# A change to a kernel

A Trainium2 kernel in raw Bass. Each change is traced through the code before it is run; then its result is given, and at the end why.

## The inputs

From the reference program:

~~~python
kernel_name = 'mk_seq_postln_d1_jaxref_r4_957358'
_drawn_inputs = setup_inputs
def setup_inputs(seed: int=0):
    np.random.seed(seed)
    _w = jnp.asarray
    def _L0_attn_setup():
        import jax, jax.numpy as jnp
        import numpy as np
        N_HEAD = 16
        def _rope_cos_sin(T, D):
            half = D // 2
            i = jnp.arange(half, dtype=jnp.float32)
            alpha = 1.0 / 10000.0 ** (2.0 * i / D)
            ang = jnp.arange(T, dtype=jnp.float32)[:, None] * alpha
            return (jnp.cos(ang), jnp.sin(ang))
        def _apply_rope(t, cos, sin):
            half = t.shape[-1] // 2
            xr, xi = (t[..., :half], t[..., half:])
            return jnp.concatenate([xr * cos - xi * sin, xr * sin + xi * cos], axis=-1)
        key = jax.random.key(seed)
        ks = jax.random.split(key, 5)
        B, T, C = (4, 512, 256)
        s = 0.02
        x = jax.random.normal(ks[0], (B, T, C), jnp.float32)
        wq = jax.random.normal(ks[1], (C, C), jnp.float32) * s
        wk = jax.random.normal(ks[2], (C, C), jnp.float32) * s
        wv = jax.random.normal(ks[3], (C, C), jnp.float32) * s
        wp = jax.random.normal(ks[4], (C, C), jnp.float32) * s
        zb = jnp.zeros((C,), jnp.float32)
        return {'x': x, 'wq': wq, 'bq': zb, 'wk': wk, 'bk': zb, 'wv': wv, 'bv': zb, 'wp': wp, 'bp': zb}
    _L0_attn_in = _L0_attn_setup()
    def _L0_ffn_setup():
        import jax, jax.numpy as jnp
        import numpy as np
        TOP_K = 8
        NUM_EXPERTS = 32
        HIDDEN = 256
        EXPERT_DIM = 128
        key = jax.random.key(seed)
        k1, k2, k3, k4 = jax.random.split(key, 4)
        hidden_states = jax.random.normal(k1, (1, 512, HIDDEN), dtype=jnp.float32)
        gate_w = jax.random.normal(k2, (NUM_EXPERTS, HIDDEN), dtype=jnp.float32) * 0.02
        gate_up_w = jax.random.normal(k3, (NUM_EXPERTS, 2 * EXPERT_DIM, HIDDEN), dtype=jnp.float32) * 0.02
        down_w = jax.random.normal(k4, (NUM_EXPERTS, HIDDEN, EXPERT_DIM), dtype=jnp.float32) * 0.02
        return {'hidden_states': hidden_states, 'gate_w': gate_w, 'gate_up_w': gate_up_w, 'down_w': down_w}
    _L0_ffn_in = _L0_ffn_setup()
    _d = {'L0_attn_x': _L0_attn_in['x'], 'L0_attn_wq': _L0_attn_in['wq'], 'L0_attn_bq': _L0_attn_in['bq'], 'L0_attn_wk': _L0_attn_in['wk'], 'L0_attn_bk': _L0_attn_in['bk'], 'L0_attn_wv': _L0_attn_in['wv'], 'L0_attn_bv': _L0_attn_in['bv'], 'L0_attn_wp': _L0_attn_in['wp'], 'L0_attn_bp': _L0_attn_in['bp'], 'L0_ffn_gate_w': _L0_ffn_in['gate_w'], 'L0_ffn_gate_up_w': _L0_ffn_in['gate_up_w'], 'L0_ffn_down_w': _L0_ffn_in['down_w']}
    _x0 = _d['L0_attn_x']
    _d['L0_attn_x'] = jax.random.normal(jax.random.fold_in(jax.random.key(seed), 1), (16, 512, 256), dtype=_x0.dtype)
    del _x0
    return _d
def setup_inputs(seed=0):
    import zlib
    import numpy as np
    out = dict(_drawn_inputs(seed))
    spreads = {'L0_attn_bq': (0.0, 0.8),
     'L0_attn_bk': (0.0, 0.8),
     'L0_attn_bv': (0.0, 0.1),
     'L0_attn_bp': (0.0, 0.1)}
    factors = {'L0_attn_wq': 8.0,
     'L0_attn_wk': 8.0,
     'L0_attn_wv': 4.666,
     'L0_ffn_gate_w': 8.0,
     'L0_ffn_gate_up_w': 8.0,
     'L0_ffn_down_w': 8.0}
    for name, (base, spread) in spreads.items():
        noise = np.random.default_rng([zlib.crc32(name.encode()), seed]).standard_normal(out[name].shape)
        drawn = base * np.exp(spread * noise) if base else spread * noise
        out[name] = jnp.asarray(drawn.astype(out[name].dtype))
    for name, factor in factors.items():
        out[name] = (out[name] * factor).astype(out[name].dtype)
    return out
~~~

## The kernel

This version passes the check below. Parts that the changes do not touch are left out, as marked.

~~~python
from contextlib import ExitStack
import numpy as np
import concourse.bass as bass
import concourse.mybir as mybir
F32 = mybir.dt.float32
BF16 = mybir.dt.bfloat16
F16 = mybir.dt.float16
I32 = mybir.dt.int32
ALU = mybir.AluOpType
ACT = mybir.ActivationFunctionType
AX = mybir.AxisListType
P = 128
B, T, C = 16, 512, 256
H, D = 16, 16
E, F, TOPK = 32, 128, 8
NT = T // P
NC = C // P
NQ = H // 4
HALF = D // 2
EPS = 1e-5
# ... lines 21 to 23 left out
DV = D + 1
# ... lines 25 to 40 left out
SLOT_NORM = (20, 21, 22)
SLOT_X1 = (24, 25)
SLOT_SPLIT = 26
# ... lines 44 to 51 stand in the diff
LE = STEPS // NQ
PLACES = [(4, 0), (4, 2), (5, 0), (5, 2), (6, 0), (6, 2), (7, 0), (7, 2), (0, 0), (0, 2), (1, 0)]
MSLOT = {at: m for m, at in enumerate(PLACES)}
MHALF = 4
# ... lines 56 to 62 stand in the diff
NDUMMY = 32
NROW = [E * rs + NDUMMY * BLK for rs in RS]
MB = GMAX * T // BLK
NSLOT = [((hi - lo) * T * TOPK // BLK + E) // 2 for lo, hi in GROUPS]
SLOT0 = [sum(NSLOT[:g]) for g in range(NG + 1)]
# ... lines 68 to 94 stand in the diff
def table_of(i):
    return [g for g, (lo, hi) in enumerate(GROUPS) if hi == i]
# ... lines 97 to 103 stand in the diff
def prep_step(i, e):
    if e % LE != PREP_K:
# ... lines 106 to 110 left out
def odd_plan():
    bank, at = {}, [0]
# ... lines 113 to 118 left out
        for half in range(2):
# ... lines 120 to 125 left out
    for m, (k, place) in enumerate(PLACES):
        if k >= MHALF:
            take(0, "max", 1, m)
    for i in range(B + 2):
        for e in range(STEPS):
# ... lines 131 to 158 left out
            if prep_step(i, e):
# ... lines 160 to 163 left out
                if stage == 1 and p in (2, 3):
                    take(i, "fin", p - 2)
    return bank
ODD_BANK = odd_plan()
# ... lines 168 to 180 stand in the diff
        def sem(name):
            return ctx.enter_context(nc.semaphore(name))
        gu_hi = sb("gu_hi", [P, E, NC, 2, F], F16)
# ... lines 184 to 198 left out
        identh = sb("identh", [P, P], F16)
        maskq = sb("maskq", [P, P], BF16)
        maskk = sb("maskk", [P, P], BF16)
        before = sb("before", [P, P], BF16)
# ... lines 203 to 205 left out
        tcol, st2 = [tiny[:, 0:6], tiny[:, 40:46]], tiny[:, 6:12]
        mv2, ve2, rs2 = tiny[:, 12:16].rearrange("p (r k) -> p r k", r=2), tiny[:, 16:18], tiny[:, 18:20]
        sm, ve, rs, rinv, rc = tiny[:, 20:24], tiny[:, 24:28], tiny[:, 28:32], tiny[:, 32:34], tiny[:, 34:36]
        nb = tiny[:, 36:40]
        rcb = sb("rcb", [P, C])
        mhalf = sb("mhalf", [P, NT])
# ... lines 212 to 214 left out
        qs = sb("qs", [P, 3, 4, T], BF16)
        ks = sb("ks", [P, 3, 4, T], BF16)
        vx = sb("vx", [P, 2 * VW])
        pT = [sb("pT0", [P, 4, T]), sb("pT1", [P, 4, T - P])]
        work = sb("work", [P, 3 * T])
        xin = sb("xin", [P, NT, C])
        xTden = sb("xTden", [P, NC, T])
        ynum = sb("ynum", [P, NC, T])
        den = sb("den", [P, H * T // P])
        qf = sb("qf", [P, 2, T])
        pbuf = sb("pbuf", [P, 2, 3, T], BF16)
        yev = sb("yev", [P, T])
# ... lines 227 to 230 left out
        x1 = sb("x1", [P, NT, C])
        x1T = sb("x1T", [P, NC, T])
        eq = x1T[:, :, :].rearrange("p a t -> p (a t)")
# ... lines 234 to 241 left out
        le = lg
        val = lg2
# ... lines 244 to 257 stand in the diff
        mgu = prep[:, 3 * C + E:3 * C + 3 * E].rearrange("p (e m) -> p e m", e=E)
        mx2 = prep[:, 3 * C + 3 * E:3 * C + 3 * E + 4].rearrange("p (r m) -> p r m", r=2)
# ... lines 260 to 273 stand in the diff
        s_cst = sem("s_cst")
        s_wnat = sem("s_wnat")
        s_row = [sem("s_row0"), sem("s_row1")]
        s_drow = [sem("s_drow0"), sem("s_drow1")]
        s_set = sem("s_set")
# ... lines 279 to 291 left out
        s_st = sem("s_st"); s_exp = sem("s_exp"); s_pv = sem("s_pv"); s_yv = sem("s_yv")
        s_yw = sem("s_yw"); s_yd = sem("s_yd"); s_dn = sem("s_dn"); s_rw = sem("s_rw")
        s_xr = sem("s_xr"); s_yn = sem("s_yn"); s_yr = sem("s_yr"); s_prj = sem("s_prj")
        s_ln1 = sem("s_ln1"); s_rs1 = sem("s_rs1"); s_nb = sem("s_nb"); s_bmm = sem("s_bmm"); s_bias = sem("s_bias"); s_x1 = sem("s_x1"); s_x1s = sem("s_x1s")
        s_x1t = sem("s_x1t"); s_x1T = sem("s_x1T"); s_gt = sem("s_gt"); s_ve = sem("s_ve")
        s_rt = sem("s_rt"); s_le = sem("s_le"); s_rank = sem("s_rank"); s_val = sem("s_val"); s_idx = sem("s_idx"); s_w8 = sem("s_w8")
        s_scat = sem("s_scat"); s_tail = sem("s_tail")
        s_tcomp = sem("s_tcomp"); s_ttr = sem("s_ttr"); s_tab = sem("s_tab")
        s_hi = sem("s_hi"); s_lo = sem("s_lo")
        s_xs = [sem(f"s_xs{k}") for k in range(NXR)]
# ... lines 302 to 316 stand in the diff
                eng.wait_ge(s, value)
        def has(i, lo, hi):
            return lo <= i <= hi
# ... lines 320 to 332 left out
        def along(v, n):
            return v.rearrange("p (m o) -> p m o", o=1).to_broadcast([P, v.shape[1], n])
# ... lines 335 to 339 left out
        class Table:
            def __init__(self, eng, row, top):
                self.eng, self.row, self.top = eng, row, top
                self.regs = [eng.alloc_register(f"block_{row}_{k}") for k in range(NREG)]
# ... lines 344 to 351 stand in the diff
                self.eng.load(self.regs[0:count], tab[self.row:self.row + 1, n:n + count])
                for k in range(count):
                    self.values[n + k] = self.eng.snap(self.regs[k], min_val=0, max_val=self.top[g])
            def __call__(self, n):
                if n not in self.values:
                    self.load(n)
                return self.values[n]
        block = ctx.enter_context(nc.Block())
        @block.sync
        def _(sp):
            for dst, src in ((ident[:, :], ident_h), (cosT[:, :], cos_t), (sinT[:, :], sin_t)):
                sp.dma_start(dst, src).then_inc(s_cst, 16)
            for dst, src in ((bqc, bq), (bkc, bk)):
                for r in range(2):
                    sp.dma_start(dst[:, r:r + 1], src.rearrange("(h r j o) -> r h j o", h=H, r=2, o=1)[r]).then_inc(s_cst, 16)
            for kc in range(NC):
                sp.dma_start(bvc[:, kc:kc + 1], bv.rearrange("(n p o) -> n p o", p=P, o=1)[kc]).then_inc(s_cst, 16)
            sp.dma_start(bias[:, :], bp.rearrange("(o c) -> o c", o=1).to_broadcast([P, C])).then_inc(s_cst, 16)
# ... lines 370 to 375 stand in the diff
                                 src.rearrange("(h r j) c -> r h j c", h=H, r=2)[r]).then_inc(s_wnat, 16)
# ... lines 377 to 379 left out
            for e in range(2):
# ... lines 381 to 387 stand in the diff
                    wait(sp, s_qkw, 192 * (b + 1))
                wait(sp, s_st, 16 * (m - 2))
                for n, dst in enumerate((qs, ks)):
# ... lines 391 to 407 left out
            def reciprocals_in(b):
# ... lines 409 to 412 left out
                for c in range(NC):
                    src = rec_dram[b][8 * c:8 * c + 8, :].rearrange("h (o t) -> h o t", o=1).to_broadcast([8, D, T])
# ... lines 415 to 420 left out
            def write_parts(b, n):
                runs = (((0, 3, 0), (3, 2, 0), (5, 1, 0)), ((0, 3, 0), (3, 2, 1), (5, 1, 2)))[n]
                wait(sp, s_pp, 2 * b + n + 1)
                dst = parts_dram[b, n].rearrange("(p r a) t -> r p a t", r=2, a=6)
                for half in range(2):
                    for at, count, part in runs:
                        src = pbuf[:, half, part:part + count, :] if n == 0 else \
# ... lines 428 to 434 stand in the diff
                    wait(sp, s_tab, g + 1)
                if e % NREG == 0:
# ... lines 437 to 443 stand in the diff
                g = GROUP_OF[n // 2]
                if n == 2 * SLOT0[g]:
                    wait(sp, s_scat, 512 * GROUPS[g][1])
# ... lines 447 to 471 stand in the diff
                if e == SLOT_DEN:
# ... lines 473 to 489 left out
            for i in range(NB):
                nxt = has(i, 0, NB - 2)
                for e in range(STEPS):
# ... lines 493 to 499 left out
                            write_parts(i + 1, n)
# ... lines 501 to 506 stand in the diff
                i, e = NB + k // STEPS, k % STEPS
# ... lines 508 to 532 stand in the diff
                wait(pool, s_p1t, 2 * b)
                pool.dma_start(xin[:, :, :], x[b].rearrange("(n p) c -> p n c", p=P)).then_inc(s_xin, 16)
            def rsqrt(b):
                wait(pool, s_ln1, LN * b + LN)
                nc.gpsimd.tensor_scalar(ve[:, :], mv[:, :, 1], 1.0, EPS, ALU.mult, ALU.add).then_inc(s_ve, 1)
                wait(pool, s_ve, b + 1)
                nc.gpsimd.tensor_tensor(rs[:, :], ve[:, :], mhalf[:, :], ALU.pow).then_inc(s_rs1, 1)
            def store_x1(b):
                wait(pool, s_x1, NT * (b + 1))
                pool.dma_start(x1_dram[b].rearrange("(n p) c -> p n c", p=P), x1[:, :, :]).then_inc(s_x1s, 16)
# ... lines 543 to 594 stand in the diff
            class Odd:
# ... lines 596 to 748 left out
            expert = Table(pe, 0, [E - 1] * NG)
            def block_turn(n):
# ... lines 751 to 753 left out
                wait(pe, s_xs[r], 16 * (n // NXR + 1))
                if n < 2:
                    wait(pe, *odd.last[k])
                wait(pe, s_xe, n - 1)
                o = ps[:, k, :].bitcast(F16)
# ... lines 759 to 765 stand in the diff
                k = bank[s % 2]
# ... lines 767 to 769 left out
                    pe.wait_ge(s_slo, E)
# ... lines 771 to 777 stand in the diff
                        return w[:, bass.ds(e, 1), kc, m, :].rearrange("p o f -> p (o f)")
                    last = hilo(ps[:, k, a * BLK:(a + 1) * BLK],
# ... lines 780 to 782 left out
            def down(s, a):
# ... lines 784 to 786 left out
                if n == 0:
                    wait(pe, s_yv, NQ * NB)
                elif n == 2 * TWO_Y:
# ... lines 790 to 796 stand in the diff
                    h_hi, h_lo = (h[:, r, a * BLK + m * P:a * BLK + (m + 1) * P] for h in (hh, hl))
# ... lines 798 to 875 left out
        def _(act):
            def actv(o, i, f, **k):
                return nc.scalar.activation(o, i, f, **k)
# ... lines 879 to 952 left out
            def exp(i, g, k, a):
# ... lines 954 to 957 left out
                actv(pT[s % 2][:, h, 0:n], ps[:, BANK_ST + h, 0:n], ACT.Exp,
                     scale=float(1.0 / np.sqrt(np.float32(D)))).then_inc(s_exp, 1)
# ... lines 960 to 970 left out
            expert = Table(act, 0, [E - 1] * NG)
            def block_copy(n):
                if n >= 2 * S:
                    return
# ... lines 975 to 982 stand in the diff
                for a in range(2):
                    actv(hf[:, s % 2, a * BLK:(a + 1) * BLK], ps[:, BANK_G[s % 2], a * BLK:(a + 1) * BLK], ACT.Tanh,
                         scale=mgh[:, bass.ds(expert(2 * s + a), 1)]).then_inc(s_th, 1)
            def upper(s):
                wait(act, s_t2, s + 1)
                wait(act, s_d, 2 * (s - 1))
                actv(hh[:, s % 2, :], hf[:, s % 2, :], ACT.Copy).then_inc(s_hh, 1)
            def rows_copy(n):
# ... lines 991 to 998 stand in the diff
            part_copy(0, 0, 1)
# ... lines 1000 to 1059 left out
        def _(dve):
# ... lines 1061 to 1064 left out
            V.tensor_copy(maskq[:, :], x1[:, 0, 0:P]).then_inc(s_set, 1)
            V.tensor_copy(maskk[:, :], x1[:, 1, 0:P]).then_inc(s_set, 1)
            V.tensor_scalar(before[:, :], x1[:, 0, 0:P], 0.0, None, ALU.is_lt).then_inc(s_set, 1)
            V.memset(ones[:, :], 1.0).then_inc(s_set, 1)
# ... lines 1069 to 1074 stand in the diff
            for kc in range(NC):
                V.tensor_copy(x1[:, 2 + kc, 0:P], bvc[:, kc:kc + 1].to_broadcast([P, P])).then_inc(s_set, 1)
            dve.wait_ge(s_set, N_SET)
# ... lines 1078 to 1105 left out
                    V.tensor_reduce(rinv[:, :], ps[:, odd_bank("fin", 0), 0:C].rearrange("p (m f) -> p m f", m=NC), axis=AX.X,
                                    op=ALU.max).then_inc(s_mid, 1)
# ... lines 1108 to 1202 left out
            def router_weights(b):
                n = [WT * b]
                def step(ins):
                    n[0] += 1
                    ins.then_inc(s_w8, 1)
                    wait(dve, s_w8, n[0])
                wait(dve, s_le, b + 1)
# ... lines 1210 to 1228 stand in the diff
                    n[0] += 1
                    ins.then_inc(s_tcomp, 1)
                    wait(dve, s_tcomp, n[0])
# ... lines 1232 to 1241 left out
                elif part == 1:
                    for k in range(5):
                        src, dst = cum[k % 2], cum[1 - k % 2]
# ... lines 1245 to 1289 left out
            def times_up(s):
                wait(dve, s_u, s + 1)
                wait(dve, s_t1, s + 1)
                V.scalar_tensor_tensor(out=hf[:, s % 2, :], in0=hf[:, s % 2, :], scalar=0.125, in1=ps[:, BANK_U[s % 2], :],
                                       op0=ALU.mult, op1=ALU.mult).then_inc(s_t2, 1)
            def lower(s):
# ... lines 1296 to 1341 stand in the diff
            def divide(b, c):
                wait(dve, s_yd, 64 * (b + 1))
                V.tensor_tensor(ynum[:, c, :], ynum[:, c, :], xTden[:, c, :], ALU.mult).then_inc(s_yn, 1)
# ... lines 1345 to 1378 left out
            def end_of_batch(i, e):
# ... lines 1380 to 1392 left out
                    router_mask(i - 1)
# ... lines 1394 to 1401 stand in the diff
            for i in range(NB):
                for e in range(STEPS):
# ... lines 1404 to 1419 left out
                    if e > 0 and prep_step(i, e - 1):
# ... lines 1421 to 1440 stand in the diff
                if i <= NB + 1:
# ... lines 1442 to 1448 stand in the diff
    ang = np.arange(T, dtype=np.float32)[:, None] * alpha
    rows = np.tile(ang.T, (H, 1))
    cos_t, sin_t = np.cos(rows).astype(np.float32), np.sin(rows).astype(np.float32)
    r = np.arange(P)
# ... lines 1453 to 1462 stand in the diff
    import concourse.bacc as _bacc
    from concourse.bass_utils import run_bass_kernel_spmd as _run
# ... lines 1465 to 1472 left out
~~~

## The check

Each version is built for the chip and then run in the instruction-level simulator with its race detector on. The run must end, and the outputs must be finite and agree with the reference within bounds. A version can fail by a data race, a semaphore race, a deadlock, NaN or inf, wrong values, a read of memory that it has not written, or a refusal by the build. The simulator fills memory that was never written with NaN and refuses most reads of bytes that still belong to an earlier tile.

## Change 1, to the kernel above

~~~diff
--- before.py
+++ after.py
@@ -44,8 +44,7 @@
 SLOT_ROUTER = 26
 SLOT_RANK = 28
 SLOT_WEIGHTS = 29
-SLOT_MATCH = (10, 11, 18)
-SLOT_TABLE = 19
+SLOT_TABLE = 10
 SLOT_TABLE_OUT = 25
 SLOT_TAILS = 27
 STEPS = 32
@@ -56,7 +55,7 @@
 SPLIT, TURN, ROWS_K = (1, 2), (2, 2), 3
 PREP_K = 2
 BLK = 256
-GROUPS = ((0, 8), (8, 13), (13, 16))
+GROUPS = ((0, 12), (12, 16))
 NG = len(GROUPS)
 GMAX = max(hi - lo for lo, hi in GROUPS)
 RS = [(hi - lo) * T + BLK for lo, hi in GROUPS]
@@ -68,27 +67,33 @@
 S = SLOT0[-1]
 LAG = 2
 TWO_Y = 2 * STEPS
-COMBINE = ((SLOT0[1] + 4, SLOT0[2] + 2), (SLOT0[2] + 4, SLOT0[3] + 2), (SLOT0[3] + 4, SLOT0[3] + 16))
-NK = COMBINE[-1][1]
-NXR = 4
-NYG = 12
+RW = 2 * C + 2 * E + 16
+NJ = 4
+TILES = [(SLOT0[g + 1] + 5, SLOT0[g + 2] + 3) for g in range(NG - 1)] + [(S + 6, S + 10)]
+NK = TILES[-1][1]
+ADD_LAG = LAG + 1
+NXR = 14
+NXT = 4
+NYR = 6
 NACC = 4
 NREG = 8
 RT = 11
 VT = 7
-WT = 7
+WT = 4
 TPARTS = [-(-2 * n // P) for n in NSLOT]
 TB = [0]
 for parts in TPARTS:
     TB.append(TB[-1] + 13 + 9 * parts)
 def plan():
-    units_at = {}
-    for (lo, hi), (first, last) in zip(GROUPS, COMBINE):
-        units = list(range(lo * NT * TOPK, hi * NT * TOPK))
-        for k, n in enumerate(units):
-            units_at.setdefault(first + k * (last - first) // len(units), []).append(n)
-    return units_at
-UNITS_AT = plan()
+    tiles_at = {}
+    for (lo, hi), (first, last) in zip(GROUPS, TILES):
+        tiles = list(range(lo * NT, hi * NT))
+        for k, q in enumerate(tiles):
+            tiles_at.setdefault(first + k * (last - first) // len(tiles), []).append(q)
+    return tiles_at
+TILES_AT = plan()
+RA = [(hi - lo) * T + BLK for lo, hi in GROUPS]
+FILLS = [(g, j, n) for g in range(NG) for j in range(NJ) for n in range(RA[g] // (2 * P))]
 GROUP_OF = [g for g in range(NG) for _ in range(NSLOT[g])]
 def batch_group(b):
     return [g for g, (lo, hi) in enumerate(GROUPS) if lo <= b < hi][0]
@@ -97,7 +102,7 @@
 def y_bank(n):
     return (6, 7)[n % 2] if n // 2 >= TWO_Y else 7
 def y_on_vector(n):
-    return n % 2 == 1 and n // 2 + LAG < COMBINE[0][0]
+    return n % 2 == 1 and n // 2 + LAG < TILES[0][0]
 def max_group(i, e):
     n = NQ * i + e // LE + (2 if e % LE >= MHALF else 1)
     return n if n < NQ * B else None
@@ -168,13 +173,13 @@
 def odd_bank(*job):
     return ODD_BANK[job]
 def build(nc, x, wq, bq, wk, bk, wv, bv, wp, bp, gate_w, gate_up_w, down_w,
-          cos_t, sin_t, ident_h, mask_h, route_h, zeros_h, out, NB=B):
+          cos_t, sin_t, ident_h, mask_h, route_h, zeros_h, ids_h, out, NB=B):
     parts_dram = nc.dram_tensor("qk_parts", [B, 2, H * KS, T], BF16, kind="Internal").ap()
     att_dram = nc.dram_tensor("attention", [B, H, 2, D, T], F32, kind="Internal").ap()
     x1_dram = nc.dram_tensor("x1_scratch", [B, T, C], F32, kind="Internal").ap()
     rec_dram = nc.dram_tensor("reciprocals", [B, H, T], F32, kind="Internal").ap()
-    xsort = [nc.dram_tensor(f"x_sorted{k}", [NROW[k], 2 * C], F16, kind="Internal").ap() for k in range(NG)]
-    ysort = [nc.dram_tensor(f"y_sorted{k}", [NROW[k], C], I32, kind="Internal").ap() for k in range(NG)]
+    xsort = [nc.dram_tensor(f"x_sorted{k}", [NROW[k], RW // 2], I32, kind="Internal").ap() for k in range(NG)]
+    yacc = [[nc.dram_tensor(f"y_sum{k}_{j}", [RA[k], C], F32, kind="Internal").ap() for j in range(NJ)] for k in range(NG)]
     with ExitStack() as ctx:
         def sb(name, shape, dt=F32):
             return ctx.enter_context(nc.sbuf_tensor(name, shape, dt))
@@ -244,14 +249,19 @@
         pos8 = v8
         base = sb("base", [P, E])
         idx = sb("idx", [P, B, NT * TOPK], I32)
-        w8 = sb("w8", [P, B, NT * TOPK])
+        ids = sb("ids", [P, B * NT], I32)
+        zero = sb("zero", [P, 2 * C])
         cum = [eq[:, at:at + 16 + E] for at in (E * MB, E * MB + 16 + E)]
         nbk = eq[:, E * MB + 2 * (16 + E):E * MB + 2 * (16 + E) + E]
         cnt = lg2[:, 0, :]
         ind = lg2[:, 1, :]
         tab = sb("tab", [3, 2 * S], I32)
         ztab = sb("ztab", [1, NG, E], I32)
-        xhl = sb("xhl", [P, NT, 2 * C], F16)
+        xhl = sb("xhl", [P, NT, RW], F16)
+        xhl_words = xhl[:, :, :].rearrange("p t c -> p (t c)")
+        xhl_w = xhl_words.bitcast(F32).rearrange("p (t c) -> p t c", t=NT)[:, :, C:C + E]
+        xhl_rows = xhl_words.bitcast(I32).rearrange("p (t c) -> p t c", t=NT)
+        xhl_id = xhl_rows[:, :, C + E]
         prep = sb("prep", [P, 3 * C + 3 * E + 8])
         mxd, rinvb, rwide = (prep[:, k * C:(k + 1) * C] for k in range(3))
         mm = prep[:, 3 * C:3 * C + E]
@@ -260,14 +270,27 @@
         rcp = prep[:, 3 * C + 3 * E + 4:3 * C + 3 * E + 8].rearrange("p (r m) -> p r m", r=2)
         wv_nat, wp_nat = (pT[0][:, k, :].rearrange("p (m c) -> p m c", m=2) for k in range(2))
         gate_nat = pT[1][0:E, 0, 0:C]
-        xnat = qs[:, 0:2, :, :].rearrange("p r h t -> p (r h t)").bitcast(F16).rearrange("p (r m c) -> p r m c", r=NXR, m=2)
-        acc = qs[:, 2, :, :].rearrange("p h t -> p (h t)").bitcast(F32).rearrange("p (r c) -> p r c", r=NACC)
-        yg = ks[:, :, :, :].rearrange("p r h t -> p (r h t)").bitcast(F32).rearrange("p (r c) -> p r c", r=NYG)
-        xT = pT[0][:, :, :].rearrange("p h t -> p (h t)").bitcast(F16).rearrange("p (r k t) -> p r k t", r=NXR, k=2 * NC)
+        row_homes = [(qs[:, :, :, :].rearrange("p r h t -> p (r h t)"), 5), (ks[:, :, :, :].rearrange("p r h t -> p (r h t)"), 5),
+                     (pT[1][:, :, :].rearrange("p h t -> p (h t)"), 2), (pbuf[:, :, :, :].rearrange("p r a t -> p (r a t)"), 2)]
+        def row_views(dt, width):
+            return [home.bitcast(dt)[:, k * 2 * width:(k + 1) * 2 * width].rearrange("p (m c) -> p m c", m=2)
+                    for home, count in row_homes for k in range(count)]
+        xnat = row_views(F16, RW)
+        xw = [v[:, :, C:C + E] for v in row_views(F32, RW // 2)]
+        xrows = row_views(I32, RW // 2)
+        xid = [v[:, :, C + E:C + E + 1] for v in xrows]
+        xT = pT[0][:, :, :].rearrange("p h t -> p (h t)").bitcast(F16).rearrange("p (r k t) -> p r k t", r=NXT, k=2 * NC)
         hf = vx[:, 0:2 * T].rearrange("p (r t) -> p r t", r=2)
         hh = vx[:, 2 * T:3 * T].bitcast(F16).rearrange("p (r t) -> p r t", r=2)
         hl = vx[:, 3 * T:4 * T].bitcast(F16).rearrange("p (r t) -> p r t", r=2)
-        ysb = work[:, 0:4 * C].rearrange("p (r m c) -> p r m c", r=2, m=2)
+        ysb = [home[:, k * 2 * C:(k + 1) * 2 * C].rearrange("p (m c) -> p m c", m=2)
+               for home, count in ((work, 3), (xin[:, :, :].rearrange("p n c -> p (n c)"), 2), (yev, 1)) for k in range(count)]
+        acc = [home.rearrange("p a b -> p (a b)").rearrange("p (j c) -> p j c", j=NJ)
+               for home in (xTden[:, :, :], ynum[:, :, :], qf[:, :, :], x1[:, :, :])]
+        fin = [home[:, k * C:(k + 1) * C] for home in (x1T[:, :, :].rearrange("p a t -> p (a t)"), xhl_words.bitcast(F32))
+               for k in range(NT)]
+        lmv = prep[:, 2 * C:2 * C + 4 * NT].rearrange("p (r k) -> p r k", r=2 * NT)
+        lve, lrs = (prep[:, 2 * C + (4 + 2 * k) * NT:2 * C + (6 + 2 * k) * NT] for k in range(2))
         x1r = prep[:, 0:2 * C].rearrange("p (r c) -> p r c", r=2)
         ps = ctx.enter_context(nc.psum_tensor("ps", [P, 8, 512], F32))
         BANK_G, BANK_U, BANK_ST, BANK_PV, BANK_X = (0, 1), (2, 3), 0, 7, (4, 5)
@@ -302,15 +325,16 @@
         s_xt = sem("s_xt"); s_xe = sem("s_xe")
         s_g = sem("s_g"); s_u = sem("s_u"); s_d = sem("s_d")
         s_th = sem("s_th"); s_t1 = sem("s_t1"); s_t2 = sem("s_t2"); s_hh = sem("s_hh"); s_h = sem("s_h")
-        s_yc = [sem("s_yc0"), sem("s_yc1")]
-        s_ys = [sem("s_ys0"), sem("s_ys1")]
-        s_yg = [sem(f"s_yg{k}") for k in range(NYG)]
+        s_yc = [sem(f"s_yc{k}") for k in range(NYR)]
+        s_zero = sem("s_zero"); s_id = sem("s_id")
+        s_add = [sem(f"s_add{k}") for k in range(NJ)]
+        s_ac = [sem(f"s_ac{k}") for k in range(NACC)]
         s_x1r = [sem("s_x1r0"), sem("s_x1r1")]
-        s_use = sem("s_use"); s_cmb = sem("s_cmb"); s_ve2 = sem("s_ve2"); s_rs2 = sem("s_rs2"); s_nrm = sem("s_nrm")
-        s_os = [sem(f"s_os{k}") for k in range(NACC)]
-        N_CST = 16 * (3 + 4 + 3 + 2 + 1)
+        s_cmb = sem("s_cmb"); s_ve2 = sem("s_ve2"); s_rs2 = sem("s_rs2"); s_nrm = sem("s_nrm")
+        s_os = [sem(f"s_os{k}") for k in range(2 * NT)]
+        N_CST = 16 * (3 + 4 + 3 + 2 + 1 + 1)
         N_WNAT = 16 * (4 + 3)
-        N_SET = 14
+        N_SET = 16
         LN = 10
         def wait(eng, s, value):
             if value > 0:
@@ -344,8 +368,8 @@
                 self.values = {}
             def load(self, n):
                 g = GROUP_OF[n // 2]
+                n -= (n - 2 * SLOT0[g]) % NREG
                 j = n - 2 * SLOT0[g]
-                assert j % NREG == 0
                 count = min(NREG, 2 * NSLOT[g] - j)
                 if j == 0:
                     wait(self.eng, s_tab, g + 1)
@@ -370,6 +394,7 @@
             sp.dma_start(x1[:, 0, 0:P], mask_h[0]).then_inc(s_cst, 16)
             sp.dma_start(x1[:, 1, 0:P], mask_h[1]).then_inc(s_cst, 16)
             sp.dma_start(route[:, :], route_h).then_inc(s_cst, 16)
+            sp.dma_start(ids[:, :], ids_h).then_inc(s_cst, 16)
             for n, src in enumerate((wq, wk)):
                 for r in range(2):
                     sp.dma_start(x1T[:, n, r * C:(r + 1) * C],
@@ -381,7 +406,7 @@
                 load_rows(sp, e)
             for g in range(NG):
                 sp.dma_start(xsort[g][E * RS[g]:E * RS[g] + BLK, :].rearrange("(a b) c -> a (b c)", a=16),
-                             zeros_h.rearrange("(a b) c -> a (b c)", a=16)).then_inc(s_tail, 16)
+                             zeros_h[g].rearrange("(a b) c -> a (b c)", a=16)).then_inc(s_tail, 16)
             def load_stack(m):
                 b, g, r = m // NQ, m % NQ, m % 3
                 if g == 0:
@@ -428,7 +453,6 @@
                             pbuf[:, half, part:part + 1, :].to_broadcast([P, count, T])
                         sp.dma_start(dst[half][:, at:at + count, :], src).then_inc(s_qkw, 16)
             x_row = Table(sp, 1, [E * rs for rs in RS])
-            y_row = Table(sp, 2, [n - BLK for n in NROW])
             tail_regs = [sp.alloc_register(f"tail_{k}") for k in range(NREG)]
             def clear_tail(g, e):
                 if e == 0:
@@ -437,7 +461,13 @@
                     sp.load(tail_regs, ztab[0:1, g, e:e + NREG])
                 row = sp.snap(tail_regs[e % NREG], min_val=0, max_val=NROW[g] - BLK)
                 sp.dma_start(xsort[g][bass.ds(row, BLK), :].rearrange("(a b) c -> a (b c)", a=16),
-                             zeros_h.rearrange("(a b) c -> a (b c)", a=16)).then_inc(s_tail, 16)
+                             zeros_h[g].rearrange("(a b) c -> a (b c)", a=16)).then_inc(s_tail, 16)
+            def zero_sums(n):
+                g, j, part = FILLS[n]
+                if n == 0:
+                    wait(sp, s_set, N_SET)
+                dst = yacc[g][j][2 * P * part:2 * P * (part + 1), :].rearrange("(p a) c -> p (a c)", a=2)
+                sp.dma_start(dst, zero[:, :]).then_inc(s_zero, 16)
             def block_in(n):
                 if n >= 2 * S:
                     return
@@ -447,25 +477,34 @@
                     wait(sp, s_tail, 16 * (NG + E * (g + 1)))
                 if n == 0:
                     wait(sp, s_st, 64 * NB)
-                wait(sp, s_xt, n - NXR + 1)
+                if n == 10:
+                    wait(sp, s_pv, 4 * NQ * NB)
+                if n >= NXR:
+                    wait(sp, s_add[(n - NXR) % NJ], 32 * ((n - NXR) // NJ + 1))
                 src = xsort[g][bass.ds(x_row(n), BLK), :].rearrange("(p m) c -> p m c", m=2)
-                sp.dma_start(xnat[:, n % NXR, :, :], src).then_inc(s_xs[n % NXR], 16)
-            def block_out(n):
-                wait(sp, s_yc[n % 2], n // 2 + 1)
-                dst = ysort[GROUP_OF[n // 2]][bass.ds(y_row(n), BLK), :].rearrange("(p m) c -> p m c", m=2)
-                sp.dma_start(dst, ysb[:, n % 2, :, :].bitcast(I32)).then_inc(s_ys[n % 2], 16)
+                sp.dma_start(xrows[n % NXR], src).then_inc(s_xs[n % NXR], 16)
             def sum_rows(q):
-                b, t = q // NT, q % NT
+                b, t, r = q // NT, q % NT, q % NACC
+                g = batch_group(b)
                 if q == 0:
                     wait(sp, s_x1s, 16 * NB)
+                    wait(sp, s_x1t, 2 * NB)
+                    wait(sp, s_lo, NB)
+                    wait(sp, s_prj, 2 * NB)
                     wait(sp, s_rcb, 1)
                     wait(sp, s_dlo, E // 2)
-                wait(sp, s_cmb, 4 * (q - 2) + 2)
+                if q == GROUPS[g][0] * NT:
+                    for j in range(NJ):
+                        wait(sp, s_add[j], 32 * (2 * SLOT0[g + 1] // NJ))
+                wait(sp, s_cmb, 5 * (q - 2) + 3)
                 sp.dma_start(x1r[:, q % 2, :], x1_dram[b, t * P:(t + 1) * P, :]).then_inc(s_x1r[q % 2], 16)
+                at = (b - GROUPS[g][0]) * T + t * P
+                for j in range(NJ):
+                    sp.dma_start(acc[r][:, j, :], yacc[g][j][at:at + P, :]).then_inc(s_ac[r], 16)
             def rows_out(q):
                 b, t = q // NT, q % NT
                 wait(sp, s_nrm, q + 1)
-                sp.dma_start(out[b, t * P:(t + 1) * P, :], acc[:, q % NACC, :]).then_inc(s_os[q % NACC], 16)
+                sp.dma_start(out[b, t * P:(t + 1) * P, :], fin[q % (2 * NT)]).then_inc(s_os[q % (2 * NT)], 16)
             def end_of_batch(i, e):
                 if e == 0:
                     residual_rows(i - 1)
@@ -501,6 +540,9 @@
                     if i > 0:
                         end_of_batch(i, e)
                     tails(i, e)
+                    fill, third = divmod(i * STEPS + e - 12, 3)
+                    if third == 0 and 0 <= fill < len(FILLS):
+                        zero_sums(fill)
             for n in range(6):
                 block_in(n)
             for k in range(NK):
@@ -508,25 +550,22 @@
                 if i == NB:
                     end_of_batch(i, e)
                 tails(i, e)
-                for a in range(2):
-                    if k < S:
+                if k < S:
+                    for a in range(2):
                         block_in(2 * k + 6 + a)
-                    if 0 <= k - LAG < S:
-                        block_out(2 * (k - LAG) + a)
-                for n in UNITS_AT.get(k - 1, ()):
-                    q, c = n // TOPK, n % TOPK
-                    if c == TOPK - 1 and q > 0:
-                        rows_out(q - 1)
-                for n in UNITS_AT.get(k, ()):
-                    q, c = n // TOPK, n % TOPK
-                    if n == 0:
-                        sum_rows(0)
-                    if c == 0 and q + 1 < B * NT:
+                for q in TILES_AT.get(k, ()):
+                    g = batch_group(q // NT)
+                    if q == GROUPS[g][0] * NT:
+                        sum_rows(q)
                         sum_rows(q + 1)
-            rows_out(B * NT - 2)
-            rows_out(B * NT - 1)
-            for r in range(NACC):
-                sp.wait_ge(s_os[r], 16 * B * NT // NACC)
+                    if q > NT:
+                        rows_out(q - NT - 1)
+                    if q + 2 < GROUPS[g][1] * NT:
+                        sum_rows(q + 2)
+            for q in range((B - 1) * NT - 1, B * NT):
+                rows_out(q)
+            for r in range(2 * NT):
+                sp.wait_ge(s_os[r], 16 * B * NT // (2 * NT))
         @block.gpsimd
         def _(pool):
             def load_x(b):
@@ -543,52 +582,58 @@
             def scatter(b, t):
                 g = batch_group(b)
                 if t == 0:
+                    wait(pool, s_scat, 512 * b)
+                    nc.gpsimd.tensor_copy(xhl_id, ids[:, b * NT:(b + 1) * NT]).then_inc(s_id, 1)
+                    wait(pool, s_id, b + 1)
                     wait(pool, s_idx, b + 1)
                     wait(pool, s_lo, b + 1)
+                    wait(pool, s_w8, WT * (b + 1))
                 for k in range(TOPK):
                     at = idx[:, b, t * TOPK + k:t * TOPK + k + 1]
                     pool.indirect_dma_start(xsort[g][:, :], bass.IndirectOffsetOnAxis(ap=at, axis=0),
-                                            xhl[:, t, :], None).then_inc(s_scat, 16)
-            def gather(n):
-                b, t, k = n // (NT * TOPK), n // TOPK % NT, n % TOPK
-                g = batch_group(b)
+                                            xhl_rows[:, t, :], None).then_inc(s_scat, 16)
+            def add_rows(n):
+                r, j = n % NYR, n % NJ
                 if n == 0:
-                    wait(pool, s_st, 64 * NB)
-                if n == GROUPS[g][0] * NT * TOPK:
-                    for r in range(2):
-                        wait(pool, s_ys[r], 16 * SLOT0[g + 1])
-                wait(pool, s_use, n - NYG + 1)
-                at = idx[:, b, t * TOPK + k:t * TOPK + k + 1]
-                pool.indirect_dma_start(yg[:, n % NYG, :].bitcast(I32), None, ysort[g][:, :],
-                                        bass.IndirectOffsetOnAxis(ap=at, axis=0)).then_inc(s_yg[n % NYG], 16)
-            def last_rsqrt(q):
-                r = q % 2
-                wait(pool, s_cmb, 4 * q + 4)
-                nc.gpsimd.tensor_scalar(ve2[:, r:r + 1], mv2[:, r, 1:2], 1.0, EPS, ALU.mult, ALU.add).then_inc(s_ve2, 1)
-                wait(pool, s_ve2, q + 1)
-                nc.gpsimd.tensor_tensor(rs2[:, r:r + 1], ve2[:, r:r + 1], mhalf[:, 0:1], ALU.pow).then_inc(s_rs2, 1)
+                    wait(pool, s_zero, 16 * len(FILLS))
+                wait(pool, s_yc[r], 2 * (n // NYR + 1))
+                wait(pool, s_add[j], 32 * (n // NJ))
+                for m in range(2):
+                    pool.indirect_dma_start(yacc[GROUP_OF[n // 2]][j][:, :], bass.IndirectOffsetOnAxis(ap=xid[n % NXR][:, m, :], axis=0),
+                                            ysb[r][:, m, :], None, compute_op=ALU.add).then_inc(s_add[j], 16)
+            def last_rsqrt(b):
+                half = b % 2
+                wait(pool, s_ve2, b + 1)
+                wait(pool, s_nrm, NT * (b - 1))
+                nc.gpsimd.tensor_tensor(lrs[:, half * NT:(half + 1) * NT], lve[:, half * NT:(half + 1) * NT], mhalf[:, :],
+                                        ALU.pow).then_inc(s_rs2, 1)
             load_x(0)
             load_x(1)
             pool.wait_ge(s_set, N_SET)
-            for i in range(NB + 2):
+            def routing(i, e):
+                if e == 0 and has(i, 2, NB + 1):
+                    scatter(i - 2, 1)
+                if e == 2 and i + 2 < NB:
+                    load_x(i + 2)
+                if e in (5, 10) and has(i, 2, NB + 1):
+                    scatter(i - 2, (5, 10).index(e) + 2)
+                if e == SLOT_NORM[0] and has(i, 1, NB):
+                    rsqrt(i - 1)
+                if e == SLOT_NORM[2] and has(i, 1, NB):
+                    store_x1(i - 1)
+                if e == 29 and has(i, 1, NB):
+                    scatter(i - 1, 0)
+            for i in range(NB):
                 for e in range(STEPS):
-                    if e == 0 and i >= 2:
-                        scatter(i - 2, 1)
-                    if e == 2 and i + 2 < NB:
-                        load_x(i + 2)
-                    if e in (5, 10) and i >= 2:
-                        scatter(i - 2, (5, 10).index(e) + 2)
-                    if e == SLOT_NORM[0] and has(i, 1, NB):
-                        rsqrt(i - 1)
-                    if e == SLOT_NORM[2] and has(i, 1, NB):
-                        store_x1(i - 1)
-                    if e == 29 and has(i, 1, NB):
-                        scatter(i - 1, 0)
-            for n in range(B * NT * TOPK):
-                gather(n)
-                if n % TOPK == 6 and n >= 2 * TOPK - 2:
-                    last_rsqrt(n // TOPK - 1)
-            last_rsqrt(B * NT - 1)
+                    routing(i, e)
+            for k in range(NK + 2):
+                routing(NB + k // STEPS, k % STEPS)
+                if ADD_LAG <= k < S + ADD_LAG:
+                    for a in range(2):
+                        add_rows(2 * (k - ADD_LAG) + a)
+                for q in TILES_AT.get(k - 2, ()):
+                    if q % NT == NT - 1:
+                        last_rsqrt(q // NT)
         @block.tensor
         def _(pe):
             mmul = nc.tensor.matmul
@@ -759,7 +804,7 @@
                 for c in range(2 * NC):
                     for m in range(2):
                         last = nc.tensor.transpose(o[:, c * BLK + m * P:c * BLK + (m + 1) * P],
-                                                   xnat[:, r, m, c * P:(c + 1) * P], identh[:, :])
+                                                   xnat[r][:, m, c * P:(c + 1) * P], identh[:, :])
                 last.then_inc(s_xt, 1)
             def gate_or_up(s, m):
                 bank, used, done = ((BANK_G, s_t1, s_g), (BANK_U, s_t2, s_u))[m]
@@ -771,7 +816,7 @@
                 wait(pe, used, s - 1)
                 for a in range(2):
                     n = 2 * s + a
-                    e, r = expert(n), n % NXR
+                    e, r = expert(n), n % NXT
                     if m == 0:
                         wait(pe, s_xe, n + 1)
                     def weights(w, kc):
@@ -790,7 +835,7 @@
                     wait(pe, *odd.last[k])
                 else:
                     last_in_bank = n - 1 if s < TWO_Y else n - 2
-                    wait(pe, s_yc[last_in_bank % 2], last_in_bank // 2 + 1)
+                    wait(pe, s_yc[last_in_bank % NYR], 2 * (last_in_bank // NYR + 1))
                 d_hi, d_lo = (dn[:, bass.ds(e, 1), p, :].rearrange("p o c -> p (o c)") for p in range(2))
                 for m in range(2):
                     o = ps[:, k, m * C:(m + 1) * C]
@@ -975,8 +1020,8 @@
                 if n == 0:
                     wait(act, s_pv, 4 * NQ * NB)
                 wait(act, s_xt, n + 1)
-                wait(act, s_u, (n - NXR) // 2 + 1)
-                actv(xT[:, n % NXR, :, :].rearrange("p k t -> p (k t)"), ps[:, BANK_X[n % 2], :].bitcast(F16), ACT.Copy).then_inc(s_xe, 1)
+                wait(act, s_u, (n - NXT) // 2 + 1)
+                actv(xT[:, n % NXT, :, :].rearrange("p k t -> p (k t)"), ps[:, BANK_X[n % 2], :].bitcast(F16), ACT.Copy).then_inc(s_xe, 1)
             def tanh(s):
                 wait(act, s_g, s + 1)
                 wait(act, s_h, s - 1)
@@ -991,8 +1036,13 @@
                 if y_on_vector(n):
                     return
                 wait(act, s_d, n + 1)
-                wait(act, s_ys[n % 2], 16 * (n // 2))
-                actv(ysb[:, n % 2, :, :].rearrange("p m c -> p (m c)"), ps[:, y_bank(n), :], ACT.Copy).then_inc(s_yc[n % 2], 1)
+                if n < NYR:
+                    wait(act, s_yw, 64 * NB)
+                else:
+                    wait(act, s_add[(n - NYR) % NJ], 32 * ((n - NYR) // NJ + 1))
+                for m in range(2):
+                    actv(ysb[n % NYR][:, m, :], ps[:, y_bank(n), m * C:(m + 1) * C], ACT.Copy,
+                         scale=xw[n % NXR][:, m, bass.ds(expert(n), 1)]).then_inc(s_yc[n % NYR], 1)
             for kc in range(NC):
                 x_out(0, kc)
             part_copy(0, 0, 0)
@@ -1069,6 +1119,8 @@
             V.memset(ks[KS:KX, :, :, :], 1.0).then_inc(s_set, 1)
             V.memset(vx[:, :], 1.0).then_inc(s_set, 1)
             V.memset(mhalf[:, :], -0.5).then_inc(s_set, 1)
+            V.memset(zero[:, :], 0.0).then_inc(s_set, 1)
+            V.memset(xhl[:, :, :], 0.0).then_inc(s_set, 1)
             V.memset(mk[:, 0:NT, :], 0.0).then_inc(s_set, 1)
             V.memset(mk[:, 2 * NT, :], 0.0).then_inc(s_set, 1)
             V.tensor_copy(base[:, :], base0[0]).then_inc(s_set, 1)
@@ -1210,19 +1262,8 @@
                 step(V.tensor_tensor(le[:, :, :], le[:, :, :], msk, ALU.mult))
                 step(V.tensor_reduce(sm[:, :], le[:, :, :], axis=AX.X, op=ALU.add))
                 step(V.reciprocal(sm[:, :], sm[:, :]))
-                step(V.tensor_tensor(le[:, :, :], le[:, :, :], along(sm[:, :], E), ALU.mult))
-            def router_match(b, part):
-                def each_k(v):
-                    return v.rearrange("p t (o e) -> p t o e", o=1).to_broadcast([P, NT, TOPK, E])
-                here = eq.rearrange("p (t k e) -> p t k e", t=NT, k=TOPK)
-                place = pos8[:, :, :].rearrange("p t (k o) -> p t k o", o=1).to_broadcast([P, NT, TOPK, E])
-                wait(dve, s_w8, WT * b + 4 + part)
-                if part == 0:
-                    V.tensor_tensor(here, each_k(val[:, :, :]), place, ALU.is_equal).then_inc(s_w8, 1)
-                elif part == 1:
-                    V.tensor_tensor(here, here, each_k(le[:, :, :]), ALU.mult).then_inc(s_w8, 1)
-                else:
-                    V.tensor_reduce(w8[:, b, :], eq.rearrange("p (k e) -> p k e", e=E), axis=AX.X, op=ALU.add).then_inc(s_w8, 1)
+                wait(dve, s_scat, 512 * b)
+                step(V.tensor_tensor(xhl_w, le[:, :, :], along(sm[:, :], E), ALU.mult))
             def block_table(g, part):
                 n = [TB[g] + (0, 6, 11, 20)[part] if part < 4 else TB[g + 1]]
                 def step(ins):
@@ -1296,46 +1337,44 @@
                 wait(dve, s_hh, s + 1)
                 wait(dve, s_d, 2 * (s - 1))
                 V.tensor_tensor(hl[:, s % 2, :], hf[:, s % 2, :], hh[:, s % 2, :], ALU.subtract).then_inc(s_h, 1)
+            expert = Table(dve, 0, [E - 1] * NG)
             def rows_copy(n):
                 if not y_on_vector(n):
                     return
                 wait(dve, s_d, n + 1)
-                wait(dve, s_ys[n % 2], 16 * (n // 2))
-                V.tensor_copy(ysb[:, n % 2, :, :].rearrange("p m c -> p (m c)"), ps[:, y_bank(n), :]).then_inc(s_yc[n % 2], 1)
-            def combine(n):
-                q, k, b = n // TOPK, n % TOPK, n // (NT * TOPK)
-                a = acc[:, q % NACC, :]
-                w = w8[:, b, n % (NT * TOPK):n % (NT * TOPK) + 1]
-                if n == 0:
-                    wait(dve, s_st, 64 * NB)
-                    wait(dve, s_w8, WT * NB)
-                wait(dve, s_yg[n % NYG], 16 * (n // NYG + 1))
-                if k == 0:
-                    wait(dve, s_os[q % NACC], 16 * (q // NACC))
-                    V.tensor_scalar(a, yg[:, n % NYG, :], w, None, ALU.mult).then_inc(s_use, 1)
+                if n < NYR:
+                    wait(dve, s_yw, 64 * NB)
                 else:
-                    wait(dve, s_use, n)
-                    V.scalar_tensor_tensor(out=a, in0=yg[:, n % NYG, :], scalar=w, in1=a,
-                                           op0=ALU.mult, op1=ALU.add).then_inc(s_use, 1)
-                if k == TOPK - 1:
-                    last_stats(q)
-                    if q > 0:
-                        last_norm(q - 1)
-            def last_stats(q):
-                a, at = acc[:, q % NACC, :], 4 * q
-                wait(dve, s_use, TOPK * (q + 1))
+                    wait(dve, s_add[(n - NYR) % NJ], 32 * ((n - NYR) // NJ + 1))
+                for m in range(2):
+                    V.tensor_scalar(ysb[n % NYR][:, m, :], ps[:, y_bank(n), m * C:(m + 1) * C],
+                                    xw[n % NXR][:, m, bass.ds(expert(n), 1)], None, ALU.mult).then_inc(s_yc[n % NYR], 1)
+            def total(q):
+                a, at, r = fin[q % (2 * NT)], 5 * q, q % 2
+                if q == 0:
+                    wait(dve, s_scat, 512 * NB)
+                wait(dve, s_ac[q % NACC], 16 * NJ * (q // NACC + 1))
+                wait(dve, s_os[q % (2 * NT)], 16 * (q // (2 * NT)))
+                V.tensor_reduce(a, acc[q % NACC].rearrange("p j c -> p c j"), axis=AX.X, op=ALU.add).then_inc(s_cmb, 1)
+                wait(dve, s_cmb, at + 1)
                 V.tensor_tensor(a, a, rcb[:, :], ALU.mult).then_inc(s_cmb, 1)
-                wait(dve, s_cmb, at + 1)
-                wait(dve, s_x1r[q % 2], 16 * (q // 2 + 1))
-                V.tensor_tensor(a, a, x1r[:, q % 2, :], ALU.add).then_inc(s_cmb, 1)
                 wait(dve, s_cmb, at + 2)
+                wait(dve, s_x1r[r], 16 * (q // 2 + 1))
+                V.tensor_tensor(a, a, x1r[:, r, :], ALU.add).then_inc(s_cmb, 1)
+                wait(dve, s_cmb, at + 3)
                 V.bn_stats(st2, a).then_inc(s_cmb, 1)
-                wait(dve, s_cmb, at + 3)
-                V.bn_aggr(mv2[:, q % 2, :], st2).then_inc(s_cmb, 1)
+                wait(dve, s_cmb, at + 4)
+                V.bn_aggr(lmv[:, q % (2 * NT), :], st2).then_inc(s_cmb, 1)
+                if q % NT == NT - 1:
+                    at, half = 5 * q + 5, q // NT % 2
+                    wait(dve, s_cmb, at)
+                    wait(dve, s_rs2, q // NT)
+                    V.tensor_scalar(lve[:, half * NT:(half + 1) * NT], lmv[:, half * NT:(half + 1) * NT, 1], EPS, None,
+                                    ALU.add).then_inc(s_ve2, 1)
             def last_norm(q):
-                a, r = acc[:, q % NACC, :], q % 2
-                wait(dve, s_rs2, q + 1)
-                V.tensor_scalar(a, a, mv2[:, r, 0:1], rs2[:, r:r + 1], ALU.subtract, ALU.mult).then_inc(s_nrm, 1)
+                a, r = fin[q % (2 * NT)], q % (2 * NT)
+                wait(dve, s_rs2, q // NT + 1)
+                V.tensor_scalar(a, a, lmv[:, r, 0:1], lrs[:, r:r + 1], ALU.subtract, ALU.mult).then_inc(s_nrm, 1)
             def reciprocals(b):
                 wait(dve, s_dn, 16 * (b + 1))
                 V.reciprocal(den[:, :], den[:, :]).then_inc(s_yr, 1)
@@ -1394,8 +1433,6 @@
                 if e == SLOT_WEIGHTS:
                     router_weights(i - 1)
             def end_of_routing(i, e):
-                if e in SLOT_MATCH:
-                    router_match(i - 2, SLOT_MATCH.index(e))
                 if 0 <= e - SLOT_TABLE < 4:
                     for t in table_of(i - 1):
                         block_table(t, e - SLOT_TABLE)
@@ -1421,20 +1458,18 @@
                         prepare(*prep_step(i, e - 1))
             for k in range(NK):
                 i, e = NB + k // STEPS, k % STEPS
-                units = UNITS_AT.get(k, [])
-                half = len(units) // 2
                 odd_job(i, e, 0)
                 if 1 <= k <= S:
                     lower(k - 1)
-                for n in units[:half]:
-                    combine(n)
                 if k < S:
                     gated(k)
                 odd_job(i, e, 1)
-                for n in units[half:]:
-                    combine(n)
                 if k < S:
                     times_up(k)
+                for q in TILES_AT.get(k, ()):
+                    total(q)
+                    if q >= NT:
+                        last_norm(q - NT)
                 odd_job(i, e, 2)
                 if i == NB:
                     end_of_batch(i, e)
@@ -1442,7 +1477,8 @@
                     end_of_routing(i, e)
                 if 0 <= k - LAG < S:
                     rows_copy(2 * (k - LAG) + 1)
-            last_norm(B * NT - 1)
+            for q in range((B - 1) * NT, B * NT):
+                last_norm(q)
 def tables():
     i = np.arange(HALF, dtype=np.float32)
     alpha = (np.float32(1.0) / np.power(np.float32(10000.0), np.float32(2.0) * i / np.float32(D))).astype(np.float32)
@@ -1453,10 +1489,15 @@
     above = np.where(r[None, :] > r[:, None], np.float32(NEG), np.float32(0))
     route = np.concatenate([r[:, None], r[:, None] + P] + [np.tile(np.arange(E) * rs + 1, (P, 1)) for rs in RS] +
                            [np.tile(np.arange(MB) * BLK, (P, 1))], 1)
+    zeros = np.zeros((NG, BLK, RW // 2), np.int32)
+    for g, (lo, hi) in enumerate(GROUPS):
+        zeros[g, :, C + E] = (hi - lo) * T + np.arange(BLK)
+    first = np.array([GROUPS[batch_group(b)][0] for b in range(B)])
+    ids = ((np.arange(B) - first)[None, :, None] * T + np.arange(NT)[None, None, :] * P + r[:, None, None]).reshape(P, B * NT)
     return {"cos_t": cos_t, "sin_t": sin_t, "ident_h": np.eye(P, dtype=np.float32),
             "mask_h": np.ascontiguousarray(np.stack([above, above.T])),
             "route_h": np.ascontiguousarray(route.astype(np.float32)),
-            "zeros_h": np.zeros((BLK, 2 * C), np.float16)}
+            "zeros_h": zeros, "ids_h": np.ascontiguousarray(ids.astype(np.int32))}
 _INS = ["L0_attn_x", "L0_attn_wq", "L0_attn_bq", "L0_attn_wk", "L0_attn_bk", "L0_attn_wv", "L0_attn_bv",
         "L0_attn_wp", "L0_attn_bp", "L0_ffn_gate_w", "L0_ffn_gate_up_w", "L0_ffn_down_w"]
 def kernel(**inputs):
~~~

### Trace

1. Hunks in order.
- Constants: `SLOT_MATCH` goes, `SLOT_TABLE` 10; `GROUPS` (0,12),(12,16); `RW` = 592, `NJ` 4, `NXR` 14, `NXT` 4, `NYR` 6, `WT` 4; `TILES_AT`, `RA`, `FILLS`.
- `build`: `ids_h`; `xsort` I32 rows of 296 words; `yacc` replaces `ysort`.
- SBUF: `ids`, `zero`, wider `xhl` carrying weights and a row id; 14 `xnat` slots in `qs`, `ks`, `pT[1]`, `pbuf`; `ysb` in `work`, `xin`, `yev`; `acc` in `xTden`, `ynum`, `qf`, `x1`; `fin` in `x1T`, `xhl`; `lmv`, `lve`, `lrs` in `prep`.
- Semaphores: `s_yc`×6, `s_zero`, `s_id`, `s_add`×4, `s_ac`×4, `s_os`×8; `N_CST`, `N_SET` raised.
- `Table.load` rounds n down.
- SP: `ids` load, `zero_sums`, new `block_in` waits, `block_out` removed, `sum_rows` loads four `acc` rows.
- Pool: id copy in `scatter`, `add_rows` (accumulating scatter), per-batch `last_rsqrt`, merged loop.
- PE, ACT: ring indices; `rows_copy` scales by `xw`.
- DVE: two memsets, weights into `xhl_w`, `router_match` removed, `total`, `last_norm`.
- Host tables: ids and tail ids.

2. Numbers. NSLOT = (192+32)//2 = 112 and (64+32)//2 = 48; SLOT0 = [0,112,160]; S = 160. TILES = [(117,163),(166,170)]; NK = 170. Group 0: q at step 117 + q·46//48, so q=0,1 at 117, q=2 at 118, q=47 at 162. Group 1: four tiles per step, 166 to 169. RA = 6400, 2304; FILLS = 4·25 + 4·9 = 136; the last fill is at 12+3·135 = 417 < 512, so `s_zero` reaches 2176.

3. Counts. One new DMA on `s_cst` matches `+ 1`; two memsets match 14→16. `router_weights` prints four `step` calls after `wait(dve, s_le, b + 1)`, equal to `WT` 4.

4. Shapes. A slot is 2·592 F16 = 2368 B. `qs` is 12288 B, five slots 11840 B; `pT[1]` is 4·384·4 = 6144 B, two slots 4736 B; `pbuf` is 6144 B. `work` holds 3·512 floats, `xin` 2·512, `yev` 512: six `ysb`. `fin[4..7]` take 1024 of 1184 floats of `xhl`. In `prep` (872 floats): `lmv` 512..528 as 8×2, `lve` 528..536, `lrs` 536..544, above `x1r` (0..512). All in bounds. SBUF growth: `zero` 2048, `ids` 256, `xhl` 640, less `w8` 2048, about 0.9 KiB; no total can be formed.

5. Who writes `xhl` pad words 289..295? `V.memset(xhl[:, :, :], 0.0)`, counted in `s_set`, and Pool has `pool.wait_ge(s_set, N_SET)` before any scatter. `xhl_id` for batch b follows `wait(pool, s_scat, 512 * b)`; the first scatter follows `s_id`, `s_w8` ≥ 4(b+1). `xhl_w` follows `wait(dve, s_scat, 512 * b)`. Both directions are closed. All these waits name full totals, and batch b's scatters cannot issue before batch b−1's total, so no partial count satisfies them.

6. `s_add` and the accumulates. `add_rows(n)` waits `s_add[j]` ≥ 32·(n//4), then issues two DMAs into `yacc[g][j]`. Pair n completes before pair n+4 issues, so the multiples of 32 are unambiguous. The two DMAs m=0,1 are in flight together; rows of one block belong to one expert, so token ids differ, and tail rows carry ids size+offset, distinct within 256 consecutive rows. The addresses written are disjoint. The Trainium skill, "DMA: Bandwidth & Descriptors", says an accumulate loses writes only on the same bytes and needs unique indices; both hold if the table aligns tails as before (lines left out).

7. Ring reuse. `block_in(14)` waits `s_add[0]` ≥ 32, add of block 0, which followed both `s_yc` increments, the down matmul and the transpose: slot 0 is free of all readers. `rows_copy(6)` waits the same add before rewriting `ysb[0]`. SP at step k loads 2k+6 and needs add 2k−8, issued by Pool at step k−1; no cycle. Group sums: 32·(224//4) = 1792 and 32·80 = 2560 are exact totals.

8. `Table` with the new callers. ACT's `rows_copy(n)` asks `expert(n)` two steps behind `tanh`. `values` caches, so no reload occurs, but `tanh(4)` loads n=8..15 into the same eight registers before `rows_copy(4)` and `(6)` use values snapped from them. Whether a snapped value survives a reload depends on `snap`; PE's `down` lags likewise, in lines left out. Left open, not judged. DVE first asks n=1, rounded to 0, j==0, so it waits `s_tab`; odd n<230 includes 225, rounded to 224, again j==0.

9. Slots 12, 13 in `pbuf`. `block_in(12)` at k=3 follows `s_st` ≥ 64·NB; the last scores need the stacks loaded from `parts_dram`, which followed the `s_qkw` wait on writes out of `pbuf`. Closed by that chain. Slots 10, 11 in `pT[1]` follow the `s_pv` wait at n==10.

10. `ysb` homes. First writes wait `s_yw` ≥ 64·NB, covering `yev`. For `xin`, the last readers precede attention of batch 15. `work` users are left out.

11. Does `acc` reuse have a wait? `sum_rows(q)` waits `s_cmb` ≥ 5(q−2)+3, past the reduce of q−4. `acc[r]` loads in flight on `s_ac[r]` are one set at a time. At q=0 the waits on `s_x1s`, `s_x1t`, `s_lo`, `s_prj` free the homes.

12. `fin[0..3]` alias `x1T`, which is `eq`, `cum`, `nbk`. Group 1's `block_table` runs at i−1 = 16, i = 17, e = 10..13, k = 42..45, long before k=117, with DVE self-waits. With MB = 24, `eq` use is 768 + 96 + 32 = 896 ≤ 1024. PE reads of `eq` finish before `s_tab`. `fin[4..7]` follow `s_scat` ≥ 512·NB at q=0.

13. Tail ordering for deadlock. DVE: `total(q)` waits `s_os` for q−8, then `last_norm(q−4)`. SP at tile q issues `rows_out(q−5)`, needing `last_norm(q−5)` after `total(q−1)`, whose loads came at tile q−3. At q=48: `sum_rows(48)`, `(49)` need `s_cmb` of q=46, 47, already loaded. `total(q)` needs `rows_out(q−8)`, issued at SP tile q−3. Final loop covers 59..63; tile 63 gave 58. `s_os` total 16·8 = 128 each. Pool: `last_rsqrt(0)` at k=121 after q=3 at 119; it blocks on DVE step 119, which needs adds up to about step 116. `last_rsqrt(15)` at k=171 < NK+2.

14. `lmv` reuse. `bn_aggr` for q=8 writes `lmv[:, 0, :]`, read by `last_norm(0)` and the `lve` op of q=3. `total(8)` waited `s_os[0]` ≥ 16, which follows `s_nrm` ≥ 1; the `lve` read precedes `s_rs2`, awaited by `last_norm(0)`. `lve` half reuse waits `s_rs2` ≥ b; `lrs` rewrite for b waits `s_nrm` ≥ 4(b−1), all norms of b−2. `st2` rewrite at q+1 follows waits on `s_cmb` past `bn_aggr(q)`? `at + 1` for q+1 is 5q+6 > 5q+5, so yes.

15. `last_norm(q)` reads `lmv` and `fin` written earlier, ordered through `s_ve2` then `s_rs2`. In `total(q)` the write to `x1r` is guarded by `s_cmb`.

16. Routing on Pool now interleaves: scatters for batches 15 end at k=42 (i=17, e=10); `routing` guards with `has`. DVE's `router_weights(15)` at k=29 needs `s_scat` ≥ 512·15, issued by Pool at k=10. Pool's `add_rows` up to k=10 need only DVE steps ≤ 9.

17. Weighing. No printed line gives a certain fault. Open points: the lagging register values of step 8 (wrong values), the unordered pair of indirect accumulates into one tensor, and a register-offset scalar pointer on DVE, on whose legality the Trainium skill does not say. The riskiest new access is the accumulate in `add_rows`, closed by `wait(pool, s_add[j], 32 * (n // NJ))` and distinct ids. The forecast is a pass, with moderate confidence.

Verdict before the run: it passes the check (chance of passing: 57 in 100).

### Result

The version passed the check. It also gave the right result on a Trainium2 chip.

## Why change 1 passed

A near version read memory that it had not written, or went out of bounds:

~~~text
RuntimeError: Attempt to read data for sbuf tensor xhl (id: 63) accessed memory that's partially uninitialized
~~~

From that version to this one (the hunks that bear on the fault; 4 others are left out):

~~~diff
--- before.py
+++ after.py
@@ -261,5 +261,6 @@
         xhl_words = xhl[:, :, :].rearrange("p t c -> p (t c)")
         xhl_w = xhl_words.bitcast(F32).rearrange("p (t c) -> p t c", t=NT)[:, :, C:C + E]
-        xhl_id = xhl_words.bitcast(I32).rearrange("p (t c) -> p t c", t=NT)[:, :, C + E]
+        xhl_rows = xhl_words.bitcast(I32).rearrange("p (t c) -> p t c", t=NT)
+        xhl_id = xhl_rows[:, :, C + E]
         prep = sb("prep", [P, 3 * C + 3 * E + 8])
         mxd, rinvb, rwide = (prep[:, k * C:(k + 1) * C] for k in range(3))
@@ -333,5 +335,5 @@
         N_CST = 16 * (3 + 4 + 3 + 2 + 1 + 1)
         N_WNAT = 16 * (4 + 3)
-        N_SET = 15
+        N_SET = 16
         LN = 10
         def wait(eng, s, value):
@@ -590,5 +592,5 @@
                     at = idx[:, b, t * TOPK + k:t * TOPK + k + 1]
                     pool.indirect_dma_start(xsort[g][:, :], bass.IndirectOffsetOnAxis(ap=at, axis=0),
-                                            xhl[:, t, :], None).then_inc(s_scat, 16)
+                                            xhl_rows[:, t, :], None).then_inc(s_scat, 16)
             def add_rows(n):
                 r, j = n % NYR, n % NJ
@@ -1119,4 +1121,5 @@
             V.memset(mhalf[:, :], -0.5).then_inc(s_set, 1)
             V.memset(zero[:, :], 0.0).then_inc(s_set, 1)
+            V.memset(xhl[:, :, :], 0.0).then_inc(s_set, 1)
             V.memset(mk[:, 0:NT, :], 0.0).then_inc(s_set, 1)
             V.memset(mk[:, 2 * NT, :], 0.0).then_inc(s_set, 1)
~~~

The weakest place is the widened row of `xhl`. `RW` is 512 + 64 + 16 = 592 F16, or 296 words. Words 0..255 hold the row data, 256..287 the weights (`xhl_w`) and 288 the id (`xhl_id`). Words 289..295 are padding with no producer, yet `scatter` reads the whole row, `xhl_rows[:, t, :]`. Before the change the row was `2 * C` wide and had no padding.

The message gives the rule for this read: a read of `xhl` that takes in partly unwritten bytes is refused. `V.memset(xhl[:, :, :], 0.0).then_inc(s_set, 1)` writes the padding. `N_SET = 16` counts it, and `pool.wait_ge(s_set, N_SET)` puts it before the id copy and the first scatter.

The near version lacked the memset and had `N_SET = 15`. It stopped on "xhl ... partially uninitialized". The message does not name the reader; it is likely the scatter of `xhl[:, t, :]`. Reading the row as I32 covers the same bytes, so that view alone would not cure it (not run). No printed compute line reads the padding, so the near version would likely be harmless on a chip (not run).

The other risk, the accumulate in `add_rows`, is ordered from block to block on each tensor by `wait(pool, s_add[j], 32 * (n // NJ))`. The two DMAs of one block have no wait between them and rely on distinct row ids.

The trace in hindsight. Step 5 decided it: it asked who writes pad words 289..295 and found the memset and the `s_set` wait. Step 17 ranked the accumulate as the riskiest access, while the near version failed on the padding.

Step 15 is false in "In `total(q)` the write to `x1r`". `total` only reads `x1r`; `sum_rows` writes it, after `wait(sp, s_cmb, 5 * (q - 2) + 3)`. Step 4 overstates the SBUF growth at about 0.9 KiB: `tab` shrinks by 128 B (`S` falls from 176 to 160) and `ztab` by 128 B (`NG` falls from 3 to 2), so the printed tensors grow by 640 B.

Steps 6 (tail alignment), 8 (engine order, `snap`), 9, 10, 11 (the homes freed at q=0) and 12 ("PE reads of `eq`") rested on left-out lines. The build and the right result on the chip settle three doubts for these inputs: the lagging `expert(n)` values, the register-offset scalar on DVE and the paired accumulates.

To carry over. When a row that a DMA moves whole is widened to carry extra fields, map every word of the new width to a writer, padding included. Check that any clearing memset is counted in the semaphore total that the DMA's engine waits for.
